# A change to a kernel

A Trainium2 kernel in raw Bass. Each change is traced through the code before it is run; then its result is given, and at the end why.

## The inputs

From the reference program:

~~~python
kernel_name = 'mk_adj_resnorm_d2_adj_r2_f394a6'
~~~

The reference program's inputs, by name, type and shape:

~~~text
x: float32 [8, 1024, 256]
adj: int32 [8, 1024, 1024]
L0_gnn_W: float32 [256, 256]
L0_gnn_b: float32 [256]
L0_gnn_attn: float32 [256, 256]
L1_gnn_attn_w: float32 [3, 512]
L1_gnn_attn_b: float32 [3]
L1_gnn_W1: float32 [3, 256, 1024]
L1_gnn_b1: float32 [3, 1024]
L1_gnn_W2: float32 [3, 1024, 256]
L1_gnn_b2: float32 [3, 256]
L1_gnn_g1: float32 [3, 256]
L1_gnn_beta1: float32 [3, 256]
L1_gnn_g2: float32 [3, 256]
L1_gnn_beta2: float32 [3, 256]
~~~

## The kernel

This version passes the check below. Parts that the changes do not touch are left out, as marked.

~~~python
from contextlib import ExitStack
import concourse.bass as bass
from concourse import mybir
P = 128
F32 = mybir.dt.float32
F32R = mybir.dt.float32r
BF16 = mybir.dt.bfloat16
I32 = mybir.dt.int32
ALU = mybir.AluOpType
ACT = mybir.ActivationFunctionType
KILO = 1024
MASKED = -1.0e30
# ... lines 13 to 15 left out
BANK = 512
# ... lines 17 to 20 left out
VS = 3
EARLY = 6
def shapes(x, w1):
    B, N, D = x.shape
    F = w1.shape[2]
# ... lines 26 to 32 left out
    for sem, value in waits:
# ... lines 34 to 40 left out
class Memory:
    ALIGN = 32
    def __init__(self, nc, ctx, x, w1):
        B, N, D, _, NT, KD, _ = shapes(x, w1)
# ... lines 45 to 51 left out
        first = -(-nc.sbuf_base // self.ALIGN) * self.ALIGN
        ctx.enter_context(nc.sbuf_tensor("arena", [P, (total + self.ALIGN) // 4], F32))
# ... lines 54 to 58 left out
        self.ident = self.place("ident", [P, P])
        self.A = ctx.enter_context(nc.psum_tensor("A", [P, BANK // P, BANK], F32))
        self.PT = ctx.enter_context(nc.psum_tensor("PT", [P, N], F32))
        self.Y = ctx.enter_context(nc.psum_tensor("Y", [P, BANK // P, D], F32))
        self.G = [self.PT[:, i * BANK:(i + 1) * BANK] for i in range(2)]
# ... lines 64 to 80 left out
def first_stage(nc, ctx, mem, x, adj, W, bias, attn, aw0, x1_dram, mask_dram, w1, s_next_x):
    B, N, D, _, NT, KD, _ = shapes(x, w1)
# ... lines 83 to 85 left out
    TC = BANK // P
# ... lines 87 to 91 left out
    def sb(name, shape, dt=F32, on="always"):
        return mem.place("a_" + name, shape, dt, on)
    def sem(name):
        return ctx.enter_context(nc.semaphore("a_" + name))
    ident = mem.ident
# ... lines 97 to 103 left out
    mv = sb("mv", [P, 2, 2])
    ve = sb("ve", [P, 2])
    rstd = sb("rstd", [P, 2])
    half = sb("half", [P, 1])
    eps = sb("eps", [P, 1])
# ... lines 109 to 128 left out
    xo = sb("xo", [P, 2, D], F32, "rows at work")
    aw = sb("aw", [P, 2, D], F32, "rows at work")
    prod = sb("prod", [P, 2, D], F32, "rows at work")
    S = [mem.A[:, 2 * i:2 * i + 2, :].rearrange("p a n -> p (a n)") for i in range(2)]
    PT = mem.PT
    O, J = (mem.Y[:, 2 * i:2 * i + 2, :].rearrange("p a d -> p (a d)") for i in range(2))
    s_id = sem("ident")
    s_idr = sem("ident_copies")
    s_half = sem("half")
# ... lines 138 to 271 left out
    def scalar(act, beside):
# ... lines 273 to 277 left out
        def proj_hi(b, par, p):
            part, c, k = p // (NC * KD), p % (NC * KD) // KD, p % KD
            act.wait_ge(s_mm, PJ * b + p + 1)
            src = bank(b, p)[:, :]
# ... lines 282 to 337 left out
    def vector(dve, beside):
# ... lines 339 to 347 left out
        def proj_lo(b, par, p):
            part, c, k = p // (NC * KD), p % (NC * KD) // KD, p % KD
            dve.wait_ge(s_phi, PJ * b + p + 1)
            src = bank(b, p)[:, :]
# ... lines 352 to 480 left out
    def tensor(pe, beside, line_copied):
# ... lines 482 to 490 left out
        def project(b, par, p, start):
# ... lines 492 to 499 left out
            if part == 0:
                for q in range(TC):
                    mm = pe.transpose(out[:, q * P:(q + 1) * P], xs[:, TC * c + q, k * P:(k + 1) * P], ident[:, :])
            elif part in (1, 2):
                src, w = (xT, wT) if part == 1 else (hT[par], at)
                pe.wait_ge(s_plo, PJ * b + NC * KD * (part - 1) + KD * (c + 1))
                cs, os = slice(c * BANK, (c + 1) * BANK), slice(k * P, (k + 1) * P)
                for i in range(KD):
                    mm = split_product(pe, out[:, :], (w[0][:, i, os], w[1][:, i, os]),
                                       (src[0][:, i, cs], src[1][:, i, cs]), i == 0, i == KD - 1)
            else:
                g = p % (NC * KD)
                for q in range(2):
                    ts = slice((2 * g + q) * P, (2 * g + q + 1) * P)
                    for i in range(KD):
                        o = out[:, q * D + i * P:q * D + (i + 1) * P]
                        pe.matmul(o, hT[par][0][:, i, ts], ident_r[:, :], start=True, stop=False)
                        mm = pe.matmul(o, hT[par][1][:, i, ts], ident_r[:, :], start=False, stop=True)
            mm.then_inc(s_mm, 1)
        def scores(b, par, j, start):
# ... lines 520 to 524 left out
            ts = slice(j * P, (j + 1) * P)
            for c in range(NC):
                cs = slice(c * BANK, (c + 1) * BANK)
                for k in range(KD):
                    mm = split_product(pe, S[j % 2][:, cs], (haT[par][0][:, k, ts], haT[par][1][:, k, ts]),
                                       (hT[par][0][:, k, cs], hT[par][1][:, k, cs]), k == 0, k == KD - 1)
            mm.then_inc(s_s, 1)
        def transpose_probs(b, j, start):
# ... lines 533 to 535 left out
            for g in range(2):
                if not start:
                    pe.wait_ge(s_tlo, 2 * n - 1 + g)
                for q in range(TC):
                    js = slice((TC * g + q) * P, (TC * g + q + 1) * P)
                    mm = pe.transpose(PT[:, js], t[j % 2][:, js], ident[:, :])
                mm.then_inc(s_tr, 1)
        def values(b, par, k, start):
# ... lines 544 to 553 left out
            for j in range(NT):
# ... lines 555 to 557 left out
                mm = pe.matmul(out[:, 0:D], hi[:, js], hn[par][1][:, j, :], start=False, stop=(j == NT - 1))
# ... lines 559 to 586 left out
def layer_buffers(nc, ctx, mem, x, w1, s_rows):
    B, N, D, F, NT, KD, KF = shapes(x, w1)
    L = Layers()
    def sb(name, shape, dt=F32, on="always"):
        return mem.place(name, shape, dt, on)
    def sem(name):
        return ctx.enter_context(nc.semaphore(name))
    LAYERS = w1.shape[0]
    DE = D + 2
    TC = BANK // P
    L.ident = mem.ident
    L.uv = mem.uv
    L.x = mem.x_rows
    L.A, L.G, L.Y, L.lines = mem.A, mem.G, mem.Y, mem.PT
    L.half = sb("half", [P, TC])
    L.minus = sb("minus", [P, TC])
    L.eps = sb("eps", [P, TC])
    L.ab = sb("ab", [P, LAYERS])
    L.ub = sb("ub", [P, 2, NT])
    L.vcol = sb("vcol", [P, NT])
    L.v8 = sb("v8", [P, VS, NT])
    L.v2 = sb("v2", [P, VS, NT])
    L.top = sb("top", [P, 2, NT])
    L.z = sb("z", [P, NT])
    L.small = sb("small", [P, 2, NT])
    L.m = sb("m", [P, NT])
    L.rcol = sb("rcol", [P, 2, NT])
    L.line = sb("line", [2 * NT, P])
    L.spare = sb("spare", [P, N], BF16)
    L.mask = [sb("mask0", [P, N], BF16)]
    mem.again("spare")
    L.early = sb("early", [P, TC, D])
    L.vrow = [sb("vrow0", [P, N], F32, "raw weights")]
    L.vrow.append(sb("vrow1", [P, N], F32, "xs"))
    L.mask += [sb(f"mask{i}", [P, N], BF16, "xs") for i in (1, 2)]
    L.t = sb("t", [P, NT, BANK], F32, "xT")
    L.rrow = sb("rrow", [P, 2, 2, BANK], F32, "weights")
    later = "adjacency and odd values"
    L.x_hi = [sb("x_hi0", [P, NT, DE], F32R, "even batch"), sb("x_hi1", [P, NT, DE], F32R, later)]
    L.x_lo = [sb("x_lo0", [P, NT, D], F32R, "even batch"), sb("x_lo1", [P, NT, D], F32R, later)]
    L.maskT = sb("maskT", [P, NT, BANK], BF16, "even batch")
    L.w = [sb(f"w{f}", [P, 4, D], F32R, "even batch" if f < EARLY else later) for f in range(KF)]
    L.x1 = sb("x1", [P, TC, D], F32, later)
    L.aw = sb("aw", [P, 2, D], F32, later)
    L.b1 = sb("b1", [P, LAYERS, KF], F32, later)
    L.b1_less = sb("b1_less", [P, LAYERS, KF], F32, later)
    L.g1 = sb("g1", [P, LAYERS, KD], F32, later)
    L.be1 = sb("be1", [P, LAYERS, KD], F32, later)
    L.b2 = sb("b2", [P, LAYERS, KD], F32, later)
    L.b2_parts = sb("b2_parts", [P, LAYERS, KD, 2], F32R, later)
    L.shift = sb("shift", [P, LAYERS, KD], F32, later)
    L.rinv = sb("rinv", [P, TC], F32, later)
    L.st = sb("st", [P, TC, 6], F32, later)
    L.mv = sb("mv", [P, TC, 2], F32, later)
    L.ve = sb("ve", [P, TC], F32, later)
    L.rstd = sb("rstd", [P, TC], F32, later)
    L.nm = sb("nm", [P, TC], F32, later)
    L.nmr = sb("nmr", [P, TC], F32, later)
    L.st2 = sb("st2", [P, TC, 6], F32, later)
    L.mv2 = sb("mv2", [P, TC, 2], F32, later)
    L.ve2 = sb("ve2", [P, TC], F32, later)
# ... lines 648 to 653 stand in the diff
    L.h_hi = sb("h_hi", [P, KD, BANK], F32R, "rows at work")
    L.h_lo = sb("h_lo", [P, KD, BANK], F32R, "rows at work")
    L.g = sb("g", [P, 2, BANK], F32, "probabilities transposed")
    L.g_hi = sb("g_hi", [P, G_RING, BANK], F32R, "probabilities transposed")
    L.g_lo = sb("g_lo", [P, G_RING, BANK], F32R, "probabilities transposed")
    L.xo = [sb("xo0", [P, TC, D], F32, "probabilities"), sb("xo1", [P, TC, D], F32, "odd keys")]
    L.prod = sb("prod", [P, 2, D], F32, "probabilities")
    L.g2 = sb("g2", [P, D], F32, "probabilities")
    L.be2 = sb("be2", [P, D], F32, "probabilities")
    L.s_consts = sem("consts")
    L.s_ones = sem("ones")
    L.s_columns = sem("columns")
    L.s_ab_in = sem("ab_in")
    L.s_b2 = sem("b2_parts")
    L.s_fold = sem("b2_folded")
    L.s_b1 = sem("b1_less")
    L.s_g2_in = sem("g2_in")
    L.s_aw_in = sem("aw_in")
    L.s_raw_in = sem("raw_in")
    L.s_raw_hi = sem("raw_hi")
    L.s_raw_lo = sem("raw_lo")
    L.s_split_out = sem("split_out")
    L.s_split_in = sem("split_in")
    L.s_x_hi = sem("x_hi")
    L.s_x_lo = sem("x_lo")
    L.s_vprep = sem("vprep")
    L.s_vlineT = sem("vlineT")
    L.s_vline = sem("vline")
    L.s_vline_out = sem("vline_out")
    L.s_vrow_in = [sem(f"vrow_in{i}") for i in range(2)]
    L.s_top = sem("top")
    L.s_cols = sem("cols")
    L.s_rlineT = sem("rlineT")
    L.s_rline = sem("rline")
    L.s_rline_out = sem("rline_out")
    L.s_rrow_in = [sem(f"rrow_in{i}") for i in range(2)]
    L.s_t = sem("t")
    L.s_tm = [sem(f"tm{i}") for i in range(4)]
    L.s_exp = sem("exp")
    L.s_lo = sem("lo")
    L.s_agg = sem("agg")
    L.s_rinv = sem("rinv")
    L.s_u = sem("u")
    L.s_st = sem("st")
    L.s_mv = sem("mv")
    L.s_rs = sem("rs")
    L.s_n1 = sem("n1")
    L.s_hT = sem("hT")
    L.s_h = sem("h")
    L.s_h_lo = sem("h_lo")
    L.s_ffn1 = sem("ffn1")
    L.s_gelu = sem("gelu")
    L.s_g_lo = sem("g_lo")
    L.s_ffn2 = sem("ffn2")
    L.s_st2 = sem("st2")
    L.s_mv2 = sem("mv2")
    L.s_rs2 = sem("rs2")
    L.s_n2 = sem("n2")
# ... lines 712 to 719 stand in the diff
    L.s_x_in = s_rows
    L.s_mask = [sem(f"mask_in{i}") for i in range(MASKS)]
    L.s_maskT = [sem(f"maskT_in{i}") for i in range(2)]
    L.s_maskT_out = [sem(f"maskT_out{i}") for i in range(2)]
# ... lines 724 to 730 left out
def graph_layers(nc, L, stage, x, rows, out, mask, turned, split, vline, rline, par):
    attn_w, attn_b, W1, b1, W2, b2, g1, be1, g2, be2 = par
    B, N, D, F, NT, KD, KF = shapes(x, W1)
    LAYERS = W1.shape[0]
    DE, TC = D + 2, BANK // P
    NCH = N // BANK
    C = B * NCH
    K = LAYERS * C
    NB = LAYERS * B
    HALF = NT // 2
    COLS = 7 * NCH
# ... lines 742 to 747 left out
    FIRST = 2 * NT
# ... lines 749 to 755 left out
    def layer_of(k):
        return k // C
    def new_layer(k):
        return k % C == 0
# ... lines 760 to 763 left out
    def split_at(k):
        f = k % C - 4
        return [f] if layer_of(k) < LAYERS - 1 and 0 <= f < KF else []
# ... lines 767 to 770 left out
    def tops_of(k):
        first = TC * k + FIRST - 1
        return [r for r in range(max(first, FIRST), first + TC) if r < NT * NB]
    def sync(sp):
# ... lines 775 to 845 left out
        def load_raw(layer, f):
            n = KF * layer + f
            if n > 0:
                sp.wait_ge(L.s_split_out, 16 * n)
            raw_weights(layer, f, L.x1 if layer > 0 else L.early, L.s_raw_in)
# ... lines 851 to 853 left out
        def load_split(layer, f):
            if f == 0:
                sp.wait_ge(L.s_split_out, 16 * KF * (layer + 1))
            if layer > 0:
                sp.wait_ge(L.s_ffn2, KF * (C * layer - 1) + f + 1)
            elif f == 0:
                sp.wait_ge(stage.s_pv, LAST)
            elif f == EARLY:
                sp.wait_ge(stage.s_pv, SLOTS)
            sp.dma_start(L.w[f][:, :, :].bitcast(F32), split[layer, f]).then_inc(L.s_split_in, 16)
        def load_norm2(layer):
            if layer == 0:
                sp.wait_ge(stage.s_tr, 2 * SLOTS)
            else:
                sp.wait_ge(L.s_scaled, 2 * C * layer)
            sp.dma_start(L.g2[:, :], g2[layer].partition_broadcast(P)).then_inc(L.s_g2_in, 16)
            sp.dma_start(L.be2[:, :], be2[layer].partition_broadcast(P)).then_inc(L.s_g2_in, 16)
        def load_attention(layer):
            if layer > 1:
                sp.wait_ge(L.s_uv, 2 * TC * C * (layer - 1))
# ... lines 874 to 889 stand in the diff
        def columns():
            sp.wait_ge(stage.s_pv, SLOTS)
            with nc.allow_non_contiguous_dma("columns of the layers' vectors"):
                for dst, src in ((L.b1, b1), (L.g1, g1), (L.be1, be1), (L.b2, b2)):
                    for layer in range(LAYERS):
                        sp.dma_start(dst[:, layer, :], src[layer].rearrange("(k p) -> p k", p=P)).then_inc(L.s_columns, 16)
        def beside(slot):
# ... lines 897 to 900 left out
            if slot + 1 in SPLIT_AT:
                load_raw(0, SPLIT_AT[slot + 1])
# ... lines 903 to 934 left out
        def rest():
# ... lines 936 to 939 left out
            for f in range(EARLY, KF):
                load_split(0, f)
            sp.wait_ge(L.s_tm[3], 32)
            load_norm2(0)
            load_attention(1)
            follow()
        def follow():
            for k in range(K + 2):
                tops = tops_of(k)
                if k % 2 == 0 and k < K - 2:
                    load_x(k // 2 + 1)
                if k == 0:
                    load_r(2)
# ... lines 953 to 964 stand in the diff
                if arriving:
                    for f in range(3):
                        load_split(arriving, f)
                if k >= 2 and layer_of(k - 2) < LAYERS - 1:
                    store(k - 2)
                if k + 2 < K:
# ... lines 971 to 975 left out
                for f in split_at(k):
                    store_split(layer_of(k) + 1, f)
                if arriving:
                    for f in range(3, KF - 3):
# ... lines 980 to 984 left out
                if arriving:
                    load_split(arriving, KF - 3)
# ... lines 987 to 1003 stand in the diff
            pool.memset(L.x_hi[i][:, :, D:D + 1].bitcast(F32), 1.0).then_inc(L.s_ones, 1)
            pool.memset(L.x_hi[i][:, :, D + 1:DE].bitcast(F32), 0.0).then_inc(L.s_ones, 1)
        def v_prepare(n):
            slot = NCH * n % C
            both = L.uv[:, slot:slot + NCH, :, :]
            if n >= B:
                pool.wait_ge(L.s_uv, 2 * TC * (NCH * n + NCH - C))
# ... lines 1011 to 1019 left out
            pool.tensor_scalar(L.ub[:, n % 2, :].rearrange("p (c t) -> p c t", c=NCH), both[:, :, 0, :],
                               L.ab[:, n // B:n // B + 1], None, ALU.add).then_inc(L.s_vprep, 1)
# ... lines 1022 to 1027 left out
        def row_columns(n, part):
            done = COLS * n + COLS // NCH * part
# ... lines 1030 to 1044 left out
            pool.tensor_tensor(L.rcol[:, 0, cs], L.ub[:, n % 2, cs], L.m[:, cs], ALU.subtract).then_inc(L.s_cols, 1)
            pool.tensor_tensor(L.rcol[:, 1, cs], L.small[:, 1, cs], L.m[:, cs], ALU.subtract).then_inc(L.s_cols, 1)
        def deviation1(k):
# ... lines 1048 to 1050 left out
            pool.tensor_tensor(L.ve[:, :], L.mv[:, :, 1], L.eps[:, :], ALU.add).then_inc(L.s_rs, 1)
            pool.wait_ge(L.s_rs, 4 * k + 1)
            pool.tensor_tensor(L.rstd[:, :], L.ve[:, :], L.half[:, :], ALU.pow).then_inc(L.s_rs, 1)
            pool.tensor_tensor(L.nm[:, :], L.mv[:, :, 0], L.minus[:, :], ALU.mult).then_inc(L.s_rs, 1)
            pool.wait_ge(L.s_rs, 4 * k + 3)
            pool.tensor_tensor(L.nmr[:, :], L.nm[:, :], L.rstd[:, :], ALU.mult).then_inc(L.s_rs, 1)
        def deviation2(m):
            if m >= 1:
                pool.wait_ge(L.s_n2, TC * m)
            pool.wait_ge(L.s_mv2, TC * (m + 1))
            pool.tensor_tensor(L.ve2[:, :], L.mv2[:, :, 1], L.eps[:, :], ALU.add).then_inc(L.s_rs2, 1)
            pool.wait_ge(L.s_rs2, 4 * m + 1)
            pool.tensor_tensor(L.rstd2[:, :], L.ve2[:, :], L.half[:, :], ALU.pow).then_inc(L.s_rs2, 1)
# ... lines 1064 to 1074 stand in the diff
                pool.wait_ge(L.s_maskT[g // 2], 16 * (k + 1))
                pool.dma_start(L.t[:, 2 * g:2 * g + 2, :], L.maskT[:, 2 * g:2 * g + 2, :], accum_op=ALU.add).then_inc(L.s_tm[g], 16)
        def beside(slot):
            if slot == 0:
                pool.memset(L.half[:, :], -0.5).then_inc(L.s_consts, 1)
                pool.memset(L.eps[:, :], EPS).then_inc(L.s_consts, 1)
                pool.memset(L.minus[:, :], -1.0).then_inc(L.s_consts, 1)
# ... lines 1082 to 1097 left out
            if slot == LAST + 2:
                row_columns(1, 1)
                add_masks(0, range(1))
            if slot in (LAST + 3, LAST + 4, LAST + 5):
                g = slot - LAST - 2
                add_masks(0, range(g, g + 1))
            if slot == LAST + 7:
                add_masks(1, range(2))
        def rest():
            add_masks(1, range(2, 4))
            deviation1(0)
            pool.wait_ge(stage.s_pv, SLOTS)
            pool.wait_ge(stage.s_t, SLOTS)
# ... lines 1111 to 1117 stand in the diff
                    for part in range(NCH):
# ... lines 1119 to 1134 stand in the diff
            act.wait_ge(L.s_vlineT, n + 1)
            if n == 1:
                act.wait_ge(L.s_vline_out, 16)
            if n >= 2:
                act.wait_ge(L.s_rline_out, 16 * (n - 1))
            act.activation(L.line[0:NT, :], src, ACT.Copy).then_inc(L.s_vline, 1)
        def copy_r_line(n, src):
            act.wait_ge(L.s_rlineT, n + 1)
            act.wait_ge(L.s_vline_out, 16 * min(n + 2, NB))
            act.activation(L.line[:, :], src, ACT.Copy).then_inc(L.s_rline, 1)
# ... lines 1145 to 1153 left out
        def exps(k, j):
            n = NT * k + j
            bias = L.v2[:, k // 2 % VS, j:j + 1]
# ... lines 1157 to 1159 left out
            if n >= P_RING:
                act.wait_ge(L.s_agg, n - P_RING + 1)
            act.activation(L.pT[0][:, n % P_RING, :], L.t[:, j, :], ACT.Exp, bias=bias).then_inc(L.s_exp, 1)
# ... lines 1163 to 1168 stand in the diff
                act.wait_ge(stage.s_uv, 2 * SLOTS)
# ... lines 1170 to 1178 stand in the diff
                act.wait_ge(L.s_rs, 4 * (k + 1))
            act.activation(L.u[:, t, :], L.u[:, t, :], ACT.Identity, bias=L.nmr[:, t:t + 1],
                           scale=L.rstd[:, t:t + 1]).then_inc(L.s_n1, 1)
# ... lines 1182 to 1192 stand in the diff
            if new_layer(m) and f == 0:
                act.wait_ge(L.s_b1, 2 * (layer_of(m) + 1))
            act.wait_ge(L.s_ffn1, n + 1)
            if n == 0:
                act.wait_ge(stage.s_pv, SLOTS)
            if n >= 2:
                act.wait_ge(L.s_g_lo, n - 1)
            act.activation(L.g[:, n % 2, :], L.G[f % 2][:, :], ACT.Gelu, bias=bias).then_inc(L.s_gelu, 1)
            if n >= G_RING:
                act.wait_ge(L.s_ffn2, n - G_RING + 1)
            act.activation(L.g_hi[:, n % G_RING, :], L.G[f % 2][:, :], ACT.Gelu, bias=bias).then_inc(L.s_gelu, 1)
# ... lines 1204 to 1225 left out
        def rest():
            for j in range(6, NT):
# ... lines 1228 to 1249 stand in the diff
                        x_hi(k + 2)
                    if f == 3:
                        for n in v_made(k):
                            copy_v_line(n, L.A[0:NT, 2, 0:P])
                        for n in r_made(k):
                            copy_r_line(n, L.A[0:2 * NT, 0, 0:P])
                    if f in (5, 6) and k < K:
                        for t in (0, 1) if f == 5 else (2, 3):
                            n1(k, t)
                    if f == 1 and k < K:
                        for i in split_at(k):
                            raw_hi(layer_of(k) + 1, i)
# ... lines 1262 to 1267 stand in the diff
            n, s = r // NT, r % NT
            if s == 0:
# ... lines 1270 to 1274 left out
            dve.tensor_tensor_reduce(out=L.spare[:, :], in0=L.vrow[VROW_AT[n]][:, :], in1=L.mask[MASK_AT[r]][:, :], scale=1.0, scalar=LOWEST,
                                     op0=ALU.add, op1=ALU.max, accum_out=L.top[:, n % 2, s:s + 1]).then_inc(L.s_top, 1)
        def score(k, j):
# ... lines 1278 to 1285 left out
            dve.scalar_tensor_tensor(L.t[:, j, :], L.rrow[:, 0, k % 2, :], L.v8[:, k // 2 % VS, j:j + 1], L.rrow[:, 1, k % 2, :],
                                     ALU.add, ALU.max).then_inc(L.s_t, 1)
# ... lines 1288 to 1292 left out
        def sums(k):
# ... lines 1294 to 1301 left out
            for t in range(TC):
                dve.scalar_tensor_tensor(L.u[:, t, :], L.A[:, t, 0:D], L.rinv[:, t:t + 1], L.x[:, k // 2 % 2, TC * (k % 2) + t, :],
                                         ALU.mult, ALU.add).then_inc(L.s_u, 1)
        def stats1(k):
            n = TC * k
            for t in range(TC):
                dve.wait_ge(L.s_u, n + t + 1)
                dve.bn_stats(L.st[:, t, :], L.u[:, t, :]).then_inc(L.s_st, 1)
            if k >= 1:
                dve.wait_ge(L.s_rs, 4 * k)
            for t in range(TC):
                dve.wait_ge(L.s_st, n + t + 1)
                dve.bn_aggr(L.mv[:, t, :], L.st[:, t, :]).then_inc(L.s_mv, 1)
        def stats2(m):
            n = TC * m
            for t in range(TC):
                if t == 0:
# ... lines 1319 to 1325 stand in the diff
            if step == 0:
                dve.wait_ge(L.s_n2, TC * (m + 1))
                if new_layer(m):
                    dve.wait_ge(L.s_g2_in, 32 * (layer_of(m) + 1))
                dve.tensor_tensor(xo[:, :, :], xo[:, :, :], L.g2[:, :].unsqueeze(1).to_broadcast([P, TC, D]),
                                  ALU.mult).then_inc(L.s_scaled, 1)
                return
            dve.wait_ge(L.s_scaled, 2 * m + 1)
            dve.tensor_tensor(xo[:, :, :], xo[:, :, :], L.be2[:, :].unsqueeze(1).to_broadcast([P, TC, D]),
                              ALU.add).then_inc(L.s_scaled, 1)
        def projections(m, tiles):
            slot = m % C
            xo = L.xo[m % 2]
            if 0 in tiles:
                dve.wait_ge(L.s_scaled, 2 * (m + 1))
                if new_layer(m):
                    dve.wait_ge(L.s_aw_in, 32 * (layer_of(m) + 1))
# ... lines 1343 to 1349 left out
        def x_lo(j, half):
# ... lines 1351 to 1353 left out
            dve.tensor_tensor(L.x_lo[par][:, s:s + 2, :], L.x[:, par, s:s + 2, :], L.x_hi[par][:, s:s + 2, 0:D].bitcast(F32),
                              ALU.subtract).then_inc(L.s_x_lo, 1)
        def less_b2(layer):
            dve.wait_ge(L.s_fold, layer + 1)
            folded = L.Y[:, 0, 0:2 * KF].rearrange("p (f i) -> p f i", i=2)
            dve.scalar_tensor_tensor(L.b1_less[:, layer, :], folded[:, :, 0], -1.0, L.b1[:, layer, :], ALU.mult,
                                     ALU.add).then_inc(L.s_b1, 1)
            dve.wait_ge(L.s_b1, 2 * layer + 1)
            dve.scalar_tensor_tensor(L.b1_less[:, layer, :], folded[:, :, 1], -1.0, L.b1_less[:, layer, :], ALU.mult,
                                     ALU.add).then_inc(L.s_b1, 1)
        def h_lo(m):
            for i in range(KD):
                dve.wait_ge(L.s_h, 2 * (KD * m + i + 1))
                dve.tensor_tensor(L.h_lo[:, i, :], L.h[:, i, :], L.h_hi[:, i, :].bitcast(F32), ALU.subtract).then_inc(L.s_h_lo, 1)
        def g_lo(m, f):
            n = KF * m + f
# ... lines 1370 to 1398 stand in the diff
            dve.tensor_tensor(to[:, 0:4:2, :].bitcast(F32R), to[:, 0:4:2, :], to[:, 1:4:2, :],
                              ALU.subtract).then_inc(L.s_raw_lo, 1)
        def shifts():
            dve.wait_ge(L.s_columns, 16 * 4 * LAYERS)
            dve.tensor_copy(L.b2_parts[:, :, :, 0], L.b2[:, :, :]).then_inc(L.s_b2, 1)
            dve.wait_ge(L.s_b2, 1)
            dve.tensor_tensor(L.b2_parts[:, :, :, 1], L.b2[:, :, :], L.b2_parts[:, :, :, 0].bitcast(F32),
                              ALU.subtract).then_inc(L.s_b2, 1)
            dve.tensor_tensor(L.shift[:, :, :], L.be1[:, :, :], L.b2[:, :, :], ALU.add).then_inc(L.s_b2, 1)
# ... lines 1408 to 1442 left out
        def rest():
            p_lo(1, 0)
            sums(0)
# ... lines 1446 to 1454 stand in the diff
                    for j in range(LEAD, LEAD + 2):
                        p_lo(k, j)
                if old:
                    stats2(k - 2)
                if agg:
# ... lines 1460 to 1464 left out
                if agg:
                    p_lo(k, NT - 1)
                if k == 1:
# ... lines 1468 to 1476 stand in the diff
                        row_top(r)
# ... lines 1478 to 1485 stand in the diff
                        for j in SCORED[f]:
                            score(k + 1, j)
                    if k == 1 and f in (2, 3):
                        x_lo(2, f - 2)
                    if f in (2, 3) and old:
                        scaled(k - 2, f - 2)
                    if f in (4, 5) and k + 2 < K:
# ... lines 1493 to 1505 stand in the diff
                    if f == 3 and agg:
                        for i in split_at(k):
                            raw_lo(layer_of(k) + 1, i)
# ... lines 1509 to 1514 stand in the diff
            pe.wait_ge(L.s_vprep, 4 * n + 1)
            pe.transpose(dst, L.vcol[:, :], L.ident[:, :]).then_inc(L.s_vlineT, 1)
        def r_line(n, dst):
            pe.wait_ge(L.s_cols, COLS * (n + 1))
            pe.transpose(dst, L.rcol[:, :, :].rearrange("p a s -> p (a s)"), L.ident[:, :]).then_inc(L.s_rlineT, 1)
# ... lines 1520 to 1523 left out
                pe.wait_ge(L.s_rline, R_AT[slot] + 1)
        def transpose_n1(m):
# ... lines 1526 to 1536 stand in the diff
            if k == 0:
                pe.wait_ge(stage.s_t, SLOTS)
# ... lines 1539 to 1544 left out
            for j in range(NT):
                n = NT * k + j
                pe.wait_ge(L.s_lo, n + 1)
                for t in range(TC):
                    ts = slice(t * P, (t + 1) * P)
# ... lines 1550 to 1552 left out
                    mm = pe.matmul(L.A[:, t, 0:D], hi, L.x_lo[par][:, j, :], start=False, stop=(j == NT - 1))
                mm.then_inc(L.s_agg, 1)
# ... lines 1555 to 1563 left out
        def fold_b2(layer):
# ... lines 1565 to 1572 left out
            for f in range(KF):
                for part in range(2):
                    for i in range(KD):
                        mm = pe.matmul(L.Y[:, 0, 2 * f:2 * f + 2], w1_part(part, f, i), L.b2_parts[:, layer, i, :],
                                       start=(f == 0 and part == 0 and i == 0), stop=(f == KF - 1 and part == 1 and i == KD - 1))
            mm.then_inc(L.s_fold, 1)
        def up(m, f):
# ... lines 1580 to 1584 left out
            for i in range(KD):
                mm = split_product(pe, L.G[f % 2][:, :], (w1_part(0, f, i), w1_part(1, f, i)),
                                   (L.h_hi[:, i, :], L.h_lo[:, i, :]), i == 0, i == KD - 1)
            mm.then_inc(L.s_ffn1, 1)
        def down(m, f):
# ... lines 1590 to 1592 left out
            for t in range(TC):
                ts = slice(t * P, (t + 1) * P)
                hi, lo = L.g_hi[:, n % G_RING, ts], L.g_lo[:, n % G_RING, ts]
                pe.matmul(L.Y[:, t, :], hi, w2_part(0, f), start=False, stop=False)
                pe.matmul(L.Y[:, t, :], hi, w2_part(1, f), start=False, stop=False)
                mm = pe.matmul(L.Y[:, t, :], lo, w2_part(0, f), start=False, stop=last and t % 2 == 1)
            mm.then_inc(L.s_ffn2, 1)
# ... lines 1600 to 1604 left out
            if slot in R_AT:
                r_line(R_AT[slot], L.lines[0:2 * NT, 0:P])
        def rest():
# ... lines 1608 to 1614 stand in the diff
                    fold_b2(layer_of(k - 1))
                up(k - 1, 0)
                up(k - 1, 1)
                residual(k - 1)
                for f in range(KF):
                    if f + 2 < KF:
                        up(k - 1, f + 2)
                    if f == 1 and k < K:
                        pe.wait_ge(L.s_u, TC * (k + 1))
                        for n in v_made(k):
                            v_line(n, L.A[0:NT, 2, 0:P])
# ... lines 1626 to 1631 stand in the diff
    engines.sync, engines.gpsimd, engines.scalar, engines.vector, engines.tensor = sync, gpsimd, scalar, vector, tensor
    return engines
def program(nc, x, adj, L0_W, L0_b, L0_attn, attn_w, attn_b, W1, b1, W2, b2, g1, beta1, g2, beta2, out):
    B, N, D, _, NT, _, _ = shapes(x, W1)
    TC = BANK // P
    C = B * N // BANK
    layers = W1.shape[0]
    rows = nc.dram_tensor("rows", (layers * C * TC, P, D), F32, kind="Internal").ap()
    mask = nc.dram_tensor("mask", (B * NT, P, N), BF16, kind="Internal").ap()
    turned = nc.dram_tensor("turned", (C, 2, P, NT // 2, BANK), BF16, kind="Internal").ap()
# ... lines 1642 to 1652 left out
        L = layer_buffers(nc, ctx, mem, x, W1, s_rows)
# ... lines 1654 to 1698 left out
~~~

## The check

Each version is built for the chip and then run in the instruction-level simulator with its race detector on. The run must end, and the outputs must be finite and agree with the reference within bounds. A version can fail by a data race, a semaphore race, a deadlock, NaN or inf, wrong values, a read of memory that it has not written, or a refusal by the build. The simulator fills memory that was never written with NaN and refuses most reads of bytes that still belong to an earlier tile.

## Change 1, to the kernel above

~~~diff
--- before.py
+++ after.py
@@ -648,6 +648,12 @@
     L.rstd2 = sb("rstd2", [P, TC], F32, later)
     L.nm2 = sb("nm2", [P, TC], F32, later)
     L.nmr2 = sb("nmr2", [P, TC], F32, later)
+    L.st3 = sb("st3", [P, TC, 6], F32, later)
+    L.mv3 = sb("mv3", [P, TC, 2], F32, later)
+    L.ve3 = sb("ve3", [P, TC], F32, later)
+    L.rstd3 = sb("rstd3", [P, TC], F32, later)
+    L.nm3 = sb("nm3", [P, TC], F32, later)
+    L.nmr3 = sb("nmr3", [P, TC], F32, later)
     L.pT = [sb("pT_hi", [P, P_RING, BANK], F32R, "odd keys"), sb("pT_lo", [P, P_RING, BANK], F32R, "odd keys")]
     L.u = sb("u", [P, TC, D], F32, "odd keys")
     L.h = sb("h", [P, KD, BANK], F32, "rows at work")
@@ -712,8 +718,14 @@
     L.s_scaled = sem("scaled")
     L.s_uv = sem("uv")
     L.s_xst = sem("xst")
+    L.s_ost = [sem(f"ost{i}") for i in range(2)]
     L.s_x1_in = sem("x1_in")
+    L.s_x1b = sem("x1b")
     L.s_fin = sem("fin")
+    L.s_fin_st = sem("fin_st")
+    L.s_tail = sem("tail")
+    L.s_tail_rs = sem("tail_rs")
+    L.s_nmr = sem("tail_nmr")
     L.s_fin_mv = sem("fin_mv")
     L.s_fin_rs = sem("fin_rs")
     L.s_out = sem("out")
@@ -874,16 +886,15 @@
             for i in range(2):
                 sp.dma_start(L.aw[:, i, :], attn_w[layer, i * D:(i + 1) * D].partition_broadcast(P)).then_inc(L.s_aw_in, 16)
         def load_x1(m):
-            if m == K - C:
-                sp.wait_ge(L.s_split_out, 16 * KF * LAYERS)
-            else:
-                sp.wait_ge(L.s_fin, m - (K - C))
+            sp.wait_ge(L.s_split_out, 16 * KF * LAYERS)
             sp.dma_start(L.x1[:, :, :], rows[m - (K - C)]).then_inc(L.s_x1_in, 16)
         def store(m):
             xo = L.xo[m % 2]
             if layer_of(m) == LAYERS - 1:
-                sp.wait_ge(L.s_out, TC * (m - (K - C) + 1))
-                sp.dma_start(out[m - (K - C)], xo[:, :, :]).then_inc(L.s_xst, 16)
+                for t in range(0, TC, 2) if m == K - 1 else (0,):
+                    n = TC if m < K - 1 else 2
+                    sp.wait_ge(L.s_out, TC * (m - (K - C)) + t + n)
+                    sp.dma_start(out[m - (K - C)][:, t:t + n, :], xo[:, t:t + n, :]).then_inc(L.s_ost[m % 2], 16)
             else:
                 sp.wait_ge(L.s_scaled, 2 * (m + 1))
                 sp.dma_start(rows[m + C], xo[:, :, :]).then_inc(L.s_xst, 16)
@@ -953,12 +964,10 @@
                 if k + 1 < C:
                     for half in range(2):
                         store_maskT(k + 1, half)
-                if 2 <= k and layer_of(k - 2) == LAYERS - 1:
-                    load_x1(k - 2)
+                if k == K - C:
+                    load_x1(K - 1)
                 if k % 2 == 1 and k + 2 < K:
                     load_r(k + 2)
-                for f in split_at(k):
-                    load_raw(layer_of(k) + 1, f)
                 for r in tops[:2]:
                     load_mask(r + MASKS)
                 arriving = layer_of(k) if k < K and new_layer(k) else 0
@@ -987,17 +996,20 @@
                     load_split(arriving, KF - 2)
                 for r in tops[2:]:
                     load_mask(r + MASKS)
+                for f in split_at(k + 1):
+                    load_raw(layer_of(k + 1) + 1, f)
                 if arriving:
                     load_split(arriving, KF - 1)
                 if k + 2 < K:
                     load_maskT(k + 2, 1)
-                if k >= 2 and layer_of(k - 2) == LAYERS - 1:
-                    store(k - 2)
+                if k >= 3 and layer_of(k - 3) == LAYERS - 1:
+                    store(k - 3)
                 if 2 <= k <= K and new_layer(k - 1):
                     load_norm2(layer_of(k - 1))
                     if layer_of(k - 1) + 1 < LAYERS:
                         load_attention(layer_of(k - 1) + 1)
-            sp.wait_ge(L.s_xst, 16 * K)
+            for i in range(2):
+                sp.wait_ge(L.s_ost[i], 16 * (C // 2 + (i == (K - 1) % 2)))
         return beside, rest
     def gpsimd(pool):
         def ones(i):
@@ -1064,11 +1076,30 @@
             pool.tensor_tensor(L.nm2[:, :], L.mv2[:, :, 0], L.minus[:, :], ALU.mult).then_inc(L.s_rs2, 1)
             pool.wait_ge(L.s_rs2, 4 * m + 3)
             pool.tensor_tensor(L.nmr2[:, :], L.nm2[:, :], L.rstd2[:, :], ALU.mult).then_inc(L.s_rs2, 1)
+        def add_first_rows(m):
+            pool.wait_ge(L.s_scaled, 2 * (m + 1))
+            pool.dma_start(L.xo[m % 2][:, :, :], rows[m - (K - C)], accum_op=ALU.add).then_inc(L.s_fin, 16)
+        def last_deviations():
+            for n, mv, ve, rstd, done, first in ((0, L.mv2, L.ve2, L.rstd2, L.s_mv2, TC * (K - 1)),
+                                                 (1, L.mv3, L.ve3, L.rstd3, L.s_fin_mv, TC * (C - 1))):
+                for p in range(2):
+                    ts = slice(2 * p, 2 * p + 2)
+                    if p == 0:
+                        pool.wait_ge((L.s_n2, L.s_out)[n], first)
+                    pool.wait_ge(done, first + 2 * p + 2)
+                    pool.tensor_tensor(ve[:, ts], mv[:, ts, 1], L.eps[:, ts], ALU.add).then_inc(L.s_tail_rs, 1)
+                    pool.wait_ge(L.s_tail_rs, 4 * n + 2 * p + 1)
+                    pool.tensor_tensor(rstd[:, ts], ve[:, ts], L.half[:, ts], ALU.pow).then_inc(L.s_tail_rs, 1)
         def deviation3(i):
+            if i >= 1:
+                pool.wait_ge(L.s_out, TC * i)
             pool.wait_ge(L.s_fin_mv, TC * (i + 1))
-            pool.tensor_tensor(L.ve2[:, :], L.mv2[:, :, 1], L.eps[:, :], ALU.add).then_inc(L.s_fin_rs, 1)
-            pool.wait_ge(L.s_fin_rs, 2 * i + 1)
-            pool.tensor_tensor(L.rstd2[:, :], L.ve2[:, :], L.half[:, :], ALU.pow).then_inc(L.s_fin_rs, 1)
+            pool.tensor_tensor(L.ve3[:, :], L.mv3[:, :, 1], L.eps[:, :], ALU.add).then_inc(L.s_fin_rs, 1)
+            pool.wait_ge(L.s_fin_rs, 4 * i + 1)
+            pool.tensor_tensor(L.rstd3[:, :], L.ve3[:, :], L.half[:, :], ALU.pow).then_inc(L.s_fin_rs, 1)
+            pool.tensor_tensor(L.nm3[:, :], L.mv3[:, :, 0], L.minus[:, :], ALU.mult).then_inc(L.s_fin_rs, 1)
+            pool.wait_ge(L.s_fin_rs, 4 * i + 3)
+            pool.tensor_tensor(L.nmr3[:, :], L.nm3[:, :], L.rstd3[:, :], ALU.mult).then_inc(L.s_fin_rs, 1)
         def add_masks(k, groups):
             for g in groups:
                 pool.wait_ge(L.s_t, NT * k + 2 * g + 2)
@@ -1111,7 +1142,7 @@
             for i in range(2):
                 pool.wait_ge(stage.s_mst[i], 16 * SLOTS // 2)
             ones(1)
-            for k in range(1, K + 2):
+            for k in range(1, K + 1):
                 if k >= 2:
                     deviation2(k - 2)
                 if k % 2 == 0 and (k + 2) // 2 < NB:
@@ -1119,16 +1150,17 @@
                         row_columns((k + 2) // 2, part)
                 for n in v_made(k):
                     v_prepare(n)
-                if k + 1 < K:
-                    add_masks(k + 1, range(1))
                 if k < K:
                     deviation1(k)
                 if k + 1 < K:
-                    add_masks(k + 1, range(1, 3))
-                if k - 2 >= K - C:
+                    add_masks(k + 1, range(2))
+                if K - C <= k - 2 < K - 1:
+                    add_first_rows(k - 2)
+                if k + 1 < K:
+                    add_masks(k + 1, range(2, 4))
+                if K - C <= k - 2 < K - 1:
                     deviation3(k - 2 - (K - C))
-                if k + 1 < K:
-                    add_masks(k + 1, range(3, 4))
+            last_deviations()
         return beside, rest
     def scalar(act):
         def copy_v_line(n, src):
@@ -1163,6 +1195,7 @@
             act.activation(L.t[:, j, :], L.t[:, j, :], ACT.Exp, bias=bias).then_inc(L.s_exp, 1)
         def h(m, i):
             layer = layer_of(m)
+            src = L.G[i][:, :] if m < K - 1 else L.A[:, i, :]
             act.wait_ge(L.s_hT, KD * m + i + 1)
             if m == 0 and i == 0:
                 act.wait_ge(L.s_b2, 3)
@@ -1170,9 +1203,9 @@
                 for j in range(2):
                     act.wait_ge(stage.s_st[j], 16 * SLOTS // 2)
             if m >= 1:
-                act.wait_ge(L.s_ffn2, KF * m)
+                act.wait_ge(L.s_ffn1, KF * m)
             for dst in (L.h, L.h_hi):
-                act.activation(dst[:, i, :], L.G[i][:, :], ACT.Identity, bias=L.shift[:, layer, i:i + 1],
+                act.activation(dst[:, i, :], src, ACT.Identity, bias=L.shift[:, layer, i:i + 1],
                                scale=L.g1[:, layer, i:i + 1]).then_inc(L.s_h, 1)
         def n1(k, t):
             if t == 0:
@@ -1182,11 +1215,33 @@
         def n2(m):
             xo = L.xo[m % 2]
             act.wait_ge(L.s_rs2, 4 * (m + 1))
-            if m >= 2:
+            if m - 2 >= K - C:
+                act.wait_ge(L.s_ost[m % 2], 16 * ((m - 2 - (K - C)) // 2 + 1))
+            elif m >= 2:
                 act.wait_ge(L.s_xst, 16 * (m - 1))
             for t in range(TC):
                 act.activation(xo[:, t, :], L.Y[:, t, :], ACT.Identity, bias=L.nmr2[:, t:t + 1],
                                scale=L.rstd2[:, t:t + 1]).then_inc(L.s_n2, 1)
+        def final_norm(m):
+            i = m - (K - C)
+            xo = L.xo[m % 2]
+            act.wait_ge(L.s_fin_rs, 4 * (i + 1))
+            for t in range(TC):
+                act.activation(xo[:, t, :], xo[:, t, :], ACT.Identity, bias=L.nmr3[:, t:t + 1],
+                               scale=L.rstd3[:, t:t + 1]).then_inc(L.s_out, 1)
+        def last_rows():
+            xo = L.xo[(K - 1) % 2]
+            act.wait_ge(L.s_ost[(K - 1) % 2], 16 * (C // 2 - 1))
+            for p in range(2):
+                act.wait_ge(L.s_nmr, p + 1)
+                for t in (2 * p, 2 * p + 1):
+                    act.activation(xo[:, t, :], L.Y[:, t, :], ACT.Identity, bias=L.nmr2[:, t:t + 1],
+                                   scale=L.rstd2[:, t:t + 1]).then_inc(L.s_n2, 1)
+            for p in range(2):
+                act.wait_ge(L.s_nmr, 2 + p + 1)
+                for t in (2 * p, 2 * p + 1):
+                    act.activation(xo[:, t, :], xo[:, t, :], ACT.Identity, bias=L.nmr3[:, t:t + 1],
+                                   scale=L.rstd3[:, t:t + 1]).then_inc(L.s_out, 1)
         def gelu(m, f):
             n = KF * m + f
             bias = L.b1_less[:, layer_of(m), f:f + 1]
@@ -1228,22 +1283,21 @@
                 exps(0, j)
             for j in range(LEAD):
                 exps(1, j)
-            for k in range(1, K + 2):
-                ffn = k <= K
+            for k in range(1, K + 1):
                 for j in range(LEAD, NT):
                     if k < K:
                         exps(k, j)
                     if k == 1 and j == NT - 3:
                         for t in range(TC):
                             n1(0, t)
-                if ffn:
-                    for i in range(KD):
-                        h(k - 1, i)
+                for i in range(KD):
+                    h(k - 1, i)
                 if k >= 2:
                     n2(k - 2)
                 for f in range(KF):
-                    if ffn:
-                        gelu(k - 1, f)
+                    gelu(k - 1, f)
+                    if f == 2 and k - 3 >= K - C:
+                        final_norm(k - 3)
                     if f == 1 and k == 1:
                         x_hi(2)
                     if f == 2 and k + 2 < K:
@@ -1262,6 +1316,8 @@
                 if k + 1 < K:
                     for j in range(LEAD):
                         exps(k + 1, j)
+            final_norm(K - 2)
+            last_rows()
         return beside, rest
     def vector(dve):
         def row_top(r):
@@ -1319,7 +1375,7 @@
                     dve.wait_ge(L.s_ffn2, KF * (m + 1))
                 dve.bn_stats(L.st2[:, t, :], L.Y[:, t, :]).then_inc(L.s_st2, 1)
             for t in range(TC):
-                dve.wait_ge(L.s_st2, n + TC * max(0, m - (K - C)) + t + 1)
+                dve.wait_ge(L.s_st2, n + t + 1)
                 dve.bn_aggr(L.mv2[:, t, :], L.st2[:, t, :]).then_inc(L.s_mv2, 1)
         def scaled(m, step):
             xo = L.xo[m % 2]
@@ -1370,29 +1426,56 @@
             dve.wait_ge(L.s_gelu, 2 * (n + 1))
             dve.tensor_tensor(L.g_lo[:, n % G_RING, :], L.g[:, n % 2, :], L.g_hi[:, n % G_RING, :].bitcast(F32),
                               ALU.subtract).then_inc(L.s_g_lo, 1)
-        def final_sum(m):
-            i = m - (K - C)
-            xo = L.xo[m % 2]
-            dve.wait_ge(L.s_x1_in, 16 * (i + 1))
-            dve.wait_ge(L.s_scaled, 2 * (m + 1))
-            dve.tensor_tensor(xo[:, :, :], xo[:, :, :], L.x1[:, :, :], ALU.add).then_inc(L.s_fin, 1)
         def final_stats(m):
             i = m - (K - C)
             xo = L.xo[m % 2]
-            n = TC * i
-            dve.wait_ge(L.s_fin, i + 1)
+            dve.wait_ge(L.s_fin, 16 * (i + 1))
             for t in range(TC):
-                dve.bn_stats(L.st2[:, t, :], xo[:, t, :]).then_inc(L.s_st2, 1)
+                dve.bn_stats(L.st3[:, t, :], xo[:, t, :]).then_inc(L.s_fin_st, 1)
+            if i >= 1:
+                dve.wait_ge(L.s_fin_rs, 4 * i)
             for t in range(TC):
-                dve.wait_ge(L.s_st2, TC * (m + 1) + n + t + 1)
-                dve.bn_aggr(L.mv2[:, t, :], L.st2[:, t, :]).then_inc(L.s_fin_mv, 1)
-        def final_norm(m):
-            i = m - (K - C)
+                dve.wait_ge(L.s_fin_st, TC * i + t + 1)
+                dve.bn_aggr(L.mv3[:, t, :], L.st3[:, t, :]).then_inc(L.s_fin_mv, 1)
+        def first_rows_shifted():
+            dve.wait_ge(L.s_x1_in, 16)
+            dve.tensor_tensor(L.x1[:, :, :], L.x1[:, :, :], L.be2[:, :].unsqueeze(1).to_broadcast([P, TC, D]), ALU.add).then_inc(L.s_x1b, 1)
+        def last_rows():
+            m = K - 1
             xo = L.xo[m % 2]
-            dve.wait_ge(L.s_fin_rs, 2 * (i + 1))
-            for t in range(TC):
-                dve.tensor_scalar(xo[:, t, :], xo[:, t, :], L.mv2[:, t, 0:1], L.rstd2[:, t:t + 1], ALU.subtract,
-                                  ALU.mult).then_inc(L.s_out, 1)
+            dve.wait_ge(L.s_ffn2, KF * K)
+            for p in range(2):
+                for t in (2 * p, 2 * p + 1):
+                    dve.bn_stats(L.st2[:, t, :], L.Y[:, t, :]).then_inc(L.s_st2, 1)
+                for t in (2 * p, 2 * p + 1):
+                    dve.wait_ge(L.s_st2, TC * m + t + 1)
+                    dve.bn_aggr(L.mv2[:, t, :], L.st2[:, t, :]).then_inc(L.s_mv2, 1)
+                if p == 0:
+                    dve.wait_ge(L.s_n2, TC * m)
+            for p in range(2):
+                ts = slice(2 * p, 2 * p + 2)
+                dve.wait_ge(L.s_tail_rs, 2 * p + 2)
+                dve.scalar_tensor_tensor(L.nmr2[:, ts], L.mv2[:, ts, 0], -1.0, L.rstd2[:, ts], ALU.mult, ALU.mult).then_inc(L.s_nmr, 1)
+            for p in range(2):
+                ts = slice(2 * p, 2 * p + 2)
+                dve.wait_ge(L.s_n2, TC * m + 2 * p + 2)
+                dve.tensor_tensor(xo[:, ts, :], xo[:, ts, :], L.g2[:, :].unsqueeze(1).to_broadcast([P, 2, D]), ALU.mult).then_inc(L.s_tail, 1)
+                dve.wait_ge(L.s_tail, 2 * p + 1)
+                dve.wait_ge(L.s_x1b, 1)
+                dve.tensor_tensor(xo[:, ts, :], xo[:, ts, :], L.x1[:, ts, :], ALU.add).then_inc(L.s_tail, 1)
+            for p in range(2):
+                dve.wait_ge(L.s_tail, 2 * p + 2)
+                for t in (2 * p, 2 * p + 1):
+                    dve.bn_stats(L.st3[:, t, :], xo[:, t, :]).then_inc(L.s_fin_st, 1)
+                if p == 0:
+                    dve.wait_ge(L.s_out, TC * (C - 1))
+                for t in (2 * p, 2 * p + 1):
+                    dve.wait_ge(L.s_fin_st, TC * (C - 1) + t + 1)
+                    dve.bn_aggr(L.mv3[:, t, :], L.st3[:, t, :]).then_inc(L.s_fin_mv, 1)
+            for p in range(2):
+                ts = slice(2 * p, 2 * p + 2)
+                dve.wait_ge(L.s_tail_rs, 4 + 2 * p + 2)
+                dve.scalar_tensor_tensor(L.nmr3[:, ts], L.mv3[:, ts, 0], -1.0, L.rstd3[:, ts], ALU.mult, ALU.mult).then_inc(L.s_nmr, 1)
         def raw_lo(layer, f):
             to = L.x1 if layer > 0 else L.early
             dve.wait_ge(L.s_raw_hi, KF * layer + f + 1)
@@ -1446,9 +1529,9 @@
             p_lo(1, 1)
             stats1(0)
             p_lo(1, 2)
-            for k in range(1, K + 2):
+            for k in range(1, K + 1):
                 old = 2 <= k
-                agg, ffn, after = k < K, k <= K, k + 1 < K
+                agg, after = k < K, k + 1 < K
                 projected = old and layer_of(k - 2) < LAYERS - 1
                 tops = tops_of(k)
                 if agg:
@@ -1468,9 +1551,8 @@
                     shifts()
                     for r in tops_of(0):
                         row_top(r)
-                if ffn:
-                    h_lo(k - 1)
-                if ffn and new_layer(k - 1):
+                h_lo(k - 1)
+                if new_layer(k - 1):
                     less_b2(layer_of(k - 1))
                 if k > 1:
                     for r in tops[1:2]:
@@ -1478,8 +1560,7 @@
                 if agg:
                     sums(k)
                 for f in range(KF):
-                    if ffn:
-                        g_lo(k - 1, f)
+                    g_lo(k - 1, f)
                     if f == 1 and agg:
                         stats1(k)
                     if after:
@@ -1493,13 +1574,10 @@
                         x_lo(k + 2, f - 4)
                     if f >= 4 and projected:
                         projections(k - 2, (f - 4,))
-                    if old and not projected:
-                        if f == 4:
-                            final_sum(k - 2)
-                        if f == 5:
-                            final_stats(k - 2)
-                        if f == 7:
-                            final_norm(k - 2)
+                    if old and not projected and f == 6:
+                        final_stats(k - 2)
+                    if k == K and f == 4:
+                        first_rows_shifted()
                     if f in (6, 7) or k == 1 and f in (4, 5):
                         for r in tops[f - 4:f - 3]:
                             row_top(r)
@@ -1509,6 +1587,7 @@
                 if after:
                     for j in range(LEAD):
                         p_lo(k + 1, j)
+            last_rows()
         return beside, rest
     def tensor(pe):
         def v_line(n, dst):
@@ -1526,11 +1605,12 @@
             pe.wait_ge(L.s_n1, TC * (m + 1))
             if m == 0:
                 pe.wait_ge(stage.s_tlo, 2 * SLOTS)
-            else:
+            elif m < K - 1:
                 pe.wait_ge(L.s_gelu, 2 * KF * m)
             for i in range(KD):
+                dst = L.G[i] if m < K - 1 else L.A[:, i, :]
                 for t in range(TC):
-                    mm = pe.transpose(L.G[i][:, t * P:(t + 1) * P], L.u[:, t, i * P:(i + 1) * P], L.ident[:, :])
+                    mm = pe.transpose(dst[:, t * P:(t + 1) * P], L.u[:, t, i * P:(i + 1) * P], L.ident[:, :])
                 mm.then_inc(L.s_hT, 1)
         def aggregate(k):
             par = k // 2 % 2
@@ -1608,7 +1688,8 @@
             aggregate(0)
             aggregate(1)
             for k in range(1, K + 1):
-                transpose_n1(k - 1)
+                if k < K:
+                    transpose_n1(k - 1)
                 if 1 < k < K:
                     aggregate(k)
                 if new_layer(k - 1):
@@ -1626,6 +1707,8 @@
                     if f == 2:
                         for n in r_made(k):
                             r_line(n, L.A[0:2 * NT, 0, 0:P])
+                    if k == K - 1 and f == KF - 1:
+                        transpose_n1(K - 1)
                     down(k - 1, f)
         return beside, line_copied, rest
     engines = Engines()
~~~

### Trace

1. The diff, in order.
- Buffers: six small `later` tensors are added (st3, mv3, ve3, rstd3, nm3, nmr3).
- Semaphores: s_ost[0..1], s_x1b, s_fin_st, s_tail, s_tail_rs, s_nmr.
- SP: `load_x1` loses its s_fin wait and is called once. The last-layer `store` moves to s_ost and splits for m = K-1. `load_raw` moves to the end of the trip before. The last-layer store uses `k - 3`. The final wait is on s_ost.
- Pool: an accumulating DMA `add_first_rows`, a new `deviation3`, `last_deviations`, regrouped add_masks, and a loop that ends at K.
- ACT: h waits on s_ffn1 and reads A for the last m. `n2` waits on s_ost. `final_norm` and `last_rows` are new.
- DVE: `final_stats` uses st3/mv3. `first_rows_shifted` and `last_rows` are new, and the loop ends at K.
- PE: the transpose for K-1 goes into A, one trip early.

2. Space. The region total is partly left out; the growth is small. All new operands of Pool, the accumulating DMA included, are in SBUF or DRAM, and PSUM is read by ACT and DVE only. The accumulating DMA is issued by Pool, which the Trainium skill's DMA page requires for accumulation.

3. Does h overwrite operands still in use under the weaker wait? `act.wait_ge(L.s_ffn1, KF * m)` is met once up(m-1, KF-1) completes. PE issues `residual(k - 1)` after up(.,1) and before up(.,2), and the Trainium skill states that matmuls complete in program order. All readers of h_hi and h_lo of m-1 are therefore finished, and DVE's h_lo(m-1) had to precede those matmuls. `down` reads g_hi and g_lo, not h. This closes.

4. The early transpose of K-1. At k = K-1, f = KF-1, PE waits s_n1 >= TC*K. ACT issues n1(K-1, 2..3) at f = 6, after gelu(K-2, 6), whose `up` PE has already issued at f = 4. No cycle arises. The destination is A banks 0 and 1. Their earlier reader is sums(K-1), and n1 acts on u, which sums produced, so A has been read. ACT's h reads `L.A[:, i, :]` after s_hT KD*(K-1)+i+1. With BANK columns each, four transposes fill it. The G banks for up(K-1, 0) come after ACT's h(K-1), which follows gelu(K-2, 7) in ACT's FIFO; the waits of `up` itself are left out.

5. Middle rows of the last layer, m = K-C+i. DVE ends scaled(m) at s_scaled 2(m+1), and Pool adds rows[i] with s_fin reaching 16(i+1). DVE's final_stats waits that value, then increments s_fin_st to 4(i+1) and s_fin_mv to 4(i+1). Pool's deviation3(i) waits s_out 4i and s_fin_mv 4(i+1), and raises s_fin_rs to 4(i+1). ACT's final_norm waits that and raises s_out to 4(i+1). For i = 0 no earlier reader exists. For i = C-2 (m = K-2), DVE and Pool act at k = K, and ACT acts after its loop. Its predecessor final_norm(K-3) is issued at k = K, f = 2, needing deviation3(C-3), which Pool did at k = K-1. Counts agree.

6. Reuse of xo. n2(m) with m-2 in the last layer waits s_ost[m%2] for 16*((i-2)//2+1), i being m-(K-C): for i = 2 it is 16, the store of i = 0. SP issues that store at k = m_store+3 = K-C+3. ACT needs it for n2(K-C+2) at k = K-C+4. This is in order. ACT's last_rows waits 16*(C//2-1), the stores of parity (K-1)%2 up to m = K-3, issued at SP trip k = K. That is reachable.

7. The tail. DVE waits s_ffn2 KF*K and raises s_mv2 to TC*(K-1)+2 and then +4. Pool raises s_tail_rs to 2 and 4. DVE's nmr2 takes s_nmr to 1 and 2, and ACT raises s_n2. DVE's s_tail counts 1, 2, 3, 4 against waits 1 and 3 for the scaled tiles and 2 and 4 for the stats. Pool's second part waits s_out TC*(C-1) and s_fin_mv, giving s_tail_rs 6 and 8, and DVE waits 6 and 8. ACT's last four activations take s_out to TC*C. first_rows_shifted at k = K, f = 4 needs be2 and x1; x1 is loaded at k = K-C after s_split_out KF*LAYERS*16, whose stores precede in SP's order. The compute chain ends.

8. Who stores the last rows? The SP loop is still `for k in range(K + 2):`, and no hunk alters it. The new call is
`if k >= 3 and layer_of(k - 3) == LAYERS - 1: store(k - 3)`.
Last trips: k = K calls store(K-3), and k = K+1 calls store(K-2). k ends there. store(K-1) would need k = K+2. The other printed call, `store(k - 2)`, is guarded by `layer_of(k - 2) < LAYERS - 1`, so it never takes K-1. In the old code k = K+1 called store(K-1), and the old total `16 * K` matched exactly one store for each m, so the left-out lines held none.

9. Does the end wait notice? `sp.wait_ge(L.s_ost[i], 16 * (C // 2 + (i == (K - 1) % 2)))`. In parity (K-2)%2 the stores are C//2, one DMA each: 16*C//2, met. In parity (K-1)%2 the stores made are those of m = K-3, K-5, ..., which is C//2 - 1. The value stays at 16*(C//2-1) and the wait asks for 16*(C//2+1). The missing 32 are exactly the two half stores `for t in range(0, TC, 2) if m == K - 1`. No other line increments s_ost. SP never passes this wait.

10. Remaining places. load_raw(f) at the end of trip k waits s_split_out 16n, the store of f-1 issued in that trip's `store_split`, so it is reachable. Pool's regrouped add_masks runs after deviation1(k), which needs sums(k) on DVE. DVE scores k+1 later without Pool's later groups being needed by sums(k). s_st2 no longer takes final stats, and `n + t + 1` agrees with TC*m.

11. Weighing. The new accesses traced carry waits, the riskiest being the transpose into A, covered by s_n1 through s_u. The unreached store is certain on every schedule: the engines should finish their work while SP waits on s_ost[(K-1)%2] for ever. The forecast is a hang at the final wait, which comes before any comparison of the unwritten last output rows.

Verdict before the run: it deadlocks (chance of passing: 3 in 100).

### Result

The version deadlocked.

~~~text
DeadlockException: Deadlock detected!
simulate(): machine quiescent with 5 timeline(s) still parked — deadlock:
  Core 0: SP is stuck at I-38127 (UnconditionalBranch, just after kernel.py:897): ost1 (Sem198) is 112 and must be >= 144. Everything found on this core that adds to it has run; SP I-2128 (DMACopy, kernel.py:897) is the last in program order.
  Core 0: DVE is stuck at I-38137 (EventSemaphore, just after kernel.py:1478): barrier_Pool_Activation_PE_DVE_SP_release (Sem97) is 0 and must be >= 1. PL I-38142 (EventSemaphore) would add 4, but comes 1 instruction after I-38141, where PL is stuck.
  Core 0: PE is stuck at I-38135 (EventSemaphore, just after kernel.py:1678): barrier_Pool_Activation_PE_DVE_SP_release (Sem97) is 0 and must be >= 1. PL I-38142 (EventSemaphore) would add 4, but comes 1 instruction after I-38141, where PL is stuck.
  Core 0: PL is stuck at I-38141 (EventSemaphore, just after kernel.py:1092): barrier_Pool_Activation_PE_DVE_SP_gather (Sem96) is 3 and must be >= 4. SP I-38138 (Drain, just after kernel.py:897) would add 1, but comes 1 instruction after I-38127, where SP is stuck.
  Core 0: ACT is stuck at I-38133 (EventSemaphore, just after kernel.py:1243): barrier_Pool_Activation_PE_DVE_SP_release (Sem97) is 0 and must be >= 1. PL I-38142 (EventSemaphore) would add 4, but comes 1 instruction after I-38141, where PL is stuck.
~~~

## Trying a fix

Steps 8 and 9 found this fault. The message's `ost1` is `s_ost[1]`: 112 is 16 * 7, from `store` up to m = K-3, and 144 is 16 * (8 + 1). The missing 32 are the two halves of `store(K - 1)`, never called; the other engines only wait at the closing barrier.

~~~diff
--- before.py
+++ after.py
@@ -1009,4 +1009,5 @@
                     if layer_of(k - 1) + 1 < LAYERS:
                         load_attention(layer_of(k - 1) + 1)
+            store(K - 1)
             for i in range(2):
                 sp.wait_ge(L.s_ost[i], 16 * (C // 2 + (i == (K - 1) % 2)))
~~~

After the loop, `store(K - 1)` waits for `s_out` at TC * (C - 1) + 2 and then + 4, which ACT's `last_rows` supplies. Its two DMAs bring `s_ost[1]` from 112 to 144. No loop guard changes, and `xo` has no later writer. What remains is that the output comparison was never reached: a wrong value in the tail or in the accumulated rows could now show. That risk looks small. Chance of passing: 88 in 100.

The patched version passed the check.

The run confirms that both halves of the last rows are now stored, that the final wait is met, and that the outputs agree with the reference; the patched version was not run on a chip. The patch cures the fault by issuing the missing call. It gives up no part of the change, and every earlier store keeps its place. As one hunk, it was tested alone.

## Why change 1 failed

The rule comes from the code: a wait must be matched by increments that are issued. Before the change the lag of `store(k - 2)` fitted the last trip of `for k in range(K + 2):`; the lag of three needs one more call. By the code a chip would be harmed too: SP would wait for ever and the last rows of `out` would stay unwritten. That is not run.

The trace in hindsight. The forecast of a deadlock was right. Steps 8 and 9 decided it, and both hold. Step 3 left the waits of `up` and `down` unseen, and step 4 said that those of `up` are left out. The message shows all four other engines at the closing barrier, so the tail chain of step 7 and the order of steps 4 to 6 came to their ends. The pass of the patched version settles the races and the values in the simulator only.

To carry over. When a call inside a software-pipelined loop is given another lag, as here from `k - 2` to `k - 3`, run the loop's last trip by hand and compare the calls made with the total that the final wait expects.
